# A change to a kernel

A Trainium2 kernel in raw Bass. Each change is traced through the code before it is run; then its result is given, and at the end why.

## The inputs

The reference program's inputs, by name, type and shape:

~~~text
x: float32 [3125, 256]
src: int32 [103125]
dst: int32 [103125]
edge_attr_8: float32 [103125, 8]
edge_weight: float32 [103125]
L0_gnn_Wq: float32 [256, 256]
L0_gnn_Wk: float32 [256, 256]
L0_gnn_Wv: float32 [256, 256]
L0_gnn_Wo: float32 [256, 256]
L0_ffn_router_w1: float32 [256, 128]
L0_ffn_router_b1: float32 [128]
L0_ffn_router_w2: float32 [128, 6]
L0_ffn_router_b2: float32 [6]
L0_ffn_expert_w1: float32 [6, 256, 256]
L0_ffn_expert_b1: float32 [6, 256]
L0_ffn_expert_w2: float32 [6, 256, 256]
L0_ffn_expert_b2: float32 [6, 256]
L0_ffn_expert_w3: float32 [6, 256, 256]
L0_ffn_expert_b3: float32 [6, 256]
L1_gnn_weight: float32 [256, 256]
L1_gnn_attn_l: float32 [4, 64]
L1_gnn_attn_r: float32 [4, 64]
L1_ffn_Wr: float32 [256, 8]
L1_ffn_br: float32 [8]
L1_ffn_W1: float32 [8, 256, 256]
L1_ffn_b1: float32 [8, 256]
L1_ffn_g1: float32 [8, 256]
L1_ffn_be1: float32 [8, 256]
L1_ffn_m1: float32 [8, 256]
L1_ffn_v1: float32 [8, 256]
L1_ffn_W2: float32 [8, 256, 256]
L1_ffn_b2: float32 [8, 256]
L1_ffn_g2: float32 [8, 256]
L1_ffn_be2: float32 [8, 256]
L1_ffn_m2: float32 [8, 256]
L1_ffn_v2: float32 [8, 256]
L1_ffn_Wo: float32 [8, 256, 256]
L1_ffn_bo: float32 [8, 256]
L2_gnn_W: float32 [2, 128, 256]
L2_gnn_b: float32 [2, 128]
L2_gnn_a: float32 [2, 256]
L2_ffn_weight: float32 [256, 256]
L2_ffn_bias: float32 [256]
L3_gnn_W: float32 [256, 256]
L3_gnn_b: float32 [256]
L3_ffn_gamma: float32 [256]
L3_ffn_beta: float32 [256]
L3_ffn_Wr: float32 [256, 8]
L3_ffn_br: float32 [8]
L3_ffn_W1: float32 [8, 256, 512]
L3_ffn_b1: float32 [8, 512]
L3_ffn_W2: float32 [8, 512, 256]
L3_ffn_b2: float32 [8, 256]
~~~

## The kernel

This version passes the check below. Parts that the changes do not touch are left out, as marked.

~~~python
# ... lines 1 to 6 stand in the diff
ALU = mybir.AluOpType
ACT = mybir.ActivationFunctionType
AX = mybir.AxisListType
P = 128
N = 3125
F = 256
E = 103125
TILES = -(-N // P)
NP = TILES * P
GROUP = 5
GROUPS = TILES // GROUP
# ... lines 18 to 22 left out
    def sb(self, name, shape, dt=fp32):
        return self.ctx.enter_context(self.nc.sbuf_tensor(f"{self.name}_{name}", shape, dt))
    def ps(self, name, shape, dt=fp32):
        return self.ctx.enter_context(self.nc.psum_tensor(f"{self.name}_{name}", shape, dt))
    def sem(self, name):
        self.sems.append(self.nc.alloc_semaphore(f"{self.name}_{name}"))
        return self.sems[-1]
# ... lines 30 to 32 left out
def rows(dram, g, n):
    return dram[bass.ds(g * n, n), :].rearrange("(t p) d -> p t d", p=P)
# ... lines 35 to 38 left out
def projection_phase(nc, name, ident_dram, a_dram, w_drams, out_drams, res_dram=None, bias_dram=None,
                     dots=(), beside=None, normalize=None, kept=None, rows_to=None, numbers=None, ahead=()):
# ... lines 41 to 46 left out
        ident = s.sb("ident", [P, P])
        w = s.sb("w", [P, 2, row])
        bias = s.sb("bias", [P, row]) if bias_dram is not None else None
# ... lines 50 to 52 left out
        stats = s.sb("stats", [P, GROUP, 6])
        mv = s.sb("mv", [P, GROUP, 2])
        std = s.sb("std", [P, GROUP])
        rstd = s.sb("rstd", [P, GROUP])
        epsb = s.sb("epsb", [P, 1])
        xn = [s.sb(f"xn{v}", [P, GROUP, F]) for v in range(2)]
# ... lines 59 to 62 left out
        po = [s.ps(f"po{i}", [P, 1024]) for i in range(2)]
# ... lines 64 to 72 left out
        eps_set = s.sem("eps_set")
        a_loaded = [s.sem(f"a_loaded{g}") for g in range(GROUPS)]
        res_loaded = s.sem("res_loaded")
        var_ready = s.sem("var_ready")
        std_ready = s.sem("std_ready")
        xn_ready = s.sem("xn_ready")
        turned = s.sem("turned")
        xT_ready = s.sem("xT_ready")
# ... lines 81 to 85 left out
        gather_rows, normalize_group = normalize(s, a_loaded) if normalize else (None, None)
        def tiles_of(g):
            return slice(g * GROUP, (g + 1) * GROUP)
# ... lines 89 to 138 left out
                def deviation(g):
                    if g < GROUPS and not normalize:
                        act.wait_ge(var_ready, g + 1)
                        act.activation(std[:], mv[:, :, 1], ACT.Sqrt, bias=epsb[:, 0:1]).then_inc(std_ready, 1)
# ... lines 143 to 168 left out
                def product(g, t):
                    at = g * GROUP + t
                    if at >= 2:
                        pe.wait_ge(tile_out, at - 1)
                    for n0, n1 in cuts:
                        for k in range(2):
                            last = nc.tensor.matmul(po[at % 2][:, n0:n1], xT[g % 2][:, t, k, :], w[:, k, n0:n1],
                                                    start=(k == 0), stop=(k == 1))
                    last.then_inc(product_ready, 1)
# ... lines 178 to 220 left out
                def measure(g):
                    if kept is None:
                        dve.wait_ge(a_loaded[g], 16)
                    for t in range(GROUP):
                        dve.bn_stats(stats[:, t, :], a[:, g * GROUP + t, :])
                    dve.drain()
                    for t in range(GROUP):
                        last = dve.bn_aggr(mv[:, t, :], stats[:, t, :])
                    last.then_inc(var_ready, 1)
                def scale(g):
                    if g >= 2:
                        dve.wait_ge(turned, g - 1)
                    if normalize:
                        normalize_group(dve, g, xn[g % 2], xn_ready)
                        return
                    dve.wait_ge(std_ready, g + 1)
                    dve.reciprocal(rstd[:], std[:])
                    dve.drain()
                    for t in range(GROUP):
                        last = dve.tensor_scalar(xn[g % 2][:, t, :], a[:, g * GROUP + t, :], mv[:, t, 0:1], rstd[:, t:t + 1],
                                                 ALU.subtract, ALU.mult)
                    last.then_inc(xn_ready, 1)
                def take(g, t):
                    at = g * GROUP + t
                    dve.wait_ge(product_ready, at + 1)
                    if t == 0 and g >= 2 and rows_to is None:
                        dve.wait_ge(stored[g % 2], 16 * len(out_drams) * (g // 2))
                    src, to = po[at % 2][:, 0:row], og[g % 2][:, t, :] if rows_to is None else rows_to[:, at, :]
                    if bias is None and res is not None and res_dram is not None:
                        dve.tensor_tensor(to, src, res[:, at, :], ALU.add).then_inc(tile_out, 1)
                    elif bias is None:
                        dve.tensor_copy(to, src).then_inc(tile_out, 1)
                    elif res_dram is not None:
                        dve.tensor_tensor(to, src, bias[:], ALU.add)
                        dve.drain()
                        dve.tensor_tensor(to, to, res[:, at, :], ALU.add).then_inc(tile_out, 1)
                    else:
                        dve.tensor_tensor(to, src, bias[:], ALU.add).then_inc(tile_out, 1)
                def prepare(g):
                    if not normalize:
                        measure(g)
                    scale(g)
# ... lines 263 to 283 left out
    Ex, _, H = w1.shape
    MB = H // P
    halves = [(0, 3), (3, GROUP)]
# ... lines 287 to 294 left out
        ident = s.sb("ident", [P, P])
# ... lines 296 to 304 left out
        epsb = s.sb("epsb", [P, 2])
# ... lines 306 to 311 left out
        stats = s.sb("stats", [P, GROUP, 6])
        mv = s.sb("mv", [P, GROUP, 2])
        std = s.sb("std", [P, GROUP])
        rstd = s.sb("rstd", [P, GROUP])
        xn = s.sb("xn", [P, GROUP, F])
        all_xT = s.sb("all_xT", [P, 2, NP])
# ... lines 318 to 327 left out
        pA = s.ps("pA", [P, 4, 512])
# ... lines 329 to 332 left out
        weights_loaded = [s.sem(f"weights_loaded{e}") for e in range(Ex)]
        bias_loaded = s.sem("bias_loaded")
        pool_set = s.sem("pool_set")
# ... lines 336 to 340 left out
        var_ready = s.sem("var_ready")
        std_ready = s.sem("std_ready")
        xn_ready = s.sem("xn_ready")
        turned = s.sem("turned")
        xT_ready = s.sem("xT_ready")
        logits_ready = s.sem("logits_ready")
# ... lines 347 to 360 left out
        loads = [(ident[:], ident_dram), (rw[:], router[0].rearrange("(k p) n -> p k n", p=P)), (rb[:], across(router[1], Ex))]
# ... lines 362 to 364 left out
        def tiles_of(g):
            return slice(g * GROUP, (g + 1) * GROUP)
# ... lines 367 to 399 left out
                def deviation(g):
                    act.wait_ge(var_ready, g + 1)
                    act.activation(std[:], mv[:, :, 1], ACT.Sqrt, bias=epsb[:, 0:1]).then_inc(std_ready, 1)
                def copy_turned(i):
                    act.wait_ge(turned, i + 1)
                    act.activation(all_xT[:, :, i * P:(i + 1) * P], turned_in(i).rearrange("p (k n) -> p k n", k=2),
                                   ACT.Copy).then_inc(xT_ready, 1)
                def exponentials(g):
                    act.wait_ge(shifted, g + 1)
                    act.activation(ex[:], z2[:], ACT.Exp).then_inc(exp_ready, 1)
                def hidden(g, e, layer):
                    j = HID * g + made(e, layer, 0) - MB
                    for t0, t1 in halves:
                        for m in range(MB):
                            act.wait_ge(hidden_product, j + 1)
                            act.activation((h1, h2)[layer][:, m, t0 * P:t1 * P], pA[:, j % 4, 0:(t1 - t0) * P],
                                           hidden_act[layer][0], bias=hb[layer][:, e, m:m + 1],
                                           scale=hs[layer][:, e, m:m + 1]).then_inc(hidden_ready, 1)
                            j += 1
# ... lines 419 to 640 left out
PAIR = 2 * P
REGION = NP + PAIR
SLABS = 3
# ... lines 644 to 650 stand in the diff
    KC = 2 if deep else MB
    HID = MB + 2 * deep
    BLOCKS = TILES + Ex
    routed = len(router) == 4
    cuts = [0, 5, 10, 15, 20, 23, 25] if slab else [0, 5, 10, 15, 20, 25]
    parts = list(zip(cuts, cuts[1:]))
    PARTS = len(parts)
    norms = 2 if inner_norm else 1
    exps = 2 if gate == "softmax_top2_softmax" else 1
    with ExitStack() as ctx:
# ... lines 661 to 666 stand in the diff
            wa = s.sb("wa", [P, Ex, 2, H])
# ... lines 668 to 672 left out
        ones = s.sb("ones", [P, P])
# ... lines 674 to 680 left out
        if routed:
            if not kept:
                rw1 = s.sb("rw1", [P, 2, P])
                rb1 = s.sb("rb1", [P, 1])
                rw2 = s.sb("rw2", [P, Ex])
            rh = s.sb("rh", [P, GROUP * P])
# ... lines 687 to 691 left out
        epsb = s.sb("epsb", [P, 1])
# ... lines 693 to 699 stand in the diff
        rstd = s.sb("rstd", [P, GROUP])
        all_xT = s.sb("all_xT", [P, 2, GROUP * P])
        steps = s.sb("steps", [P, Ex, Ex], i32)
        prior = s.sb("prior", [P, Ex, Ex])
# ... lines 704 to 712 left out
        region = s.sb("region", [P, Ex], i32)
        regionf = s.sb("regionf", [P, Ex])
        offset = s.sb("offset", [P, GROUP + 1, Ex])
        spot_all = s.sb("spot", [P, GROUP, Ex])
        place = s.sb("place", [P, 2, TILES])
# ... lines 718 to 724 left out
        count = s.sb("count", [P, BLOCKS + 1], i32)
        countf = s.sb("countf", [P, BLOCKS + 1])
# ... lines 727 to 735 left out
        xs = s.sb("xs", [P, 2, ROW])
# ... lines 737 to 752 left out
        pA = [s.ps(f"pA{j}", [P, 512]) for j in range(4)]
# ... lines 754 to 759 stand in the diff
        late_loaded = [s.sem(f"late_loaded{e}") for e in range(Ex)]
# ... lines 761 to 767 left out
        cells_cleared = s.sem("cells_cleared")
# ... lines 769 to 774 stand in the diff
        turned = s.sem("turned")
        xT_ready = s.sem("xT_ready")
        router_hidden = s.sem("router_hidden")
        router_act = s.sem("router_act")
        logits_ready = s.sem("logits_ready")
# ... lines 780 to 784 left out
        place_ready = s.sem("place_ready")
# ... lines 786 to 799 left out
        consts = [(ident[:], ident_dram), (earlier[:], before_dram), (rb[:], across(router[-1], Ex))]
# ... lines 801 to 805 left out
        if inner_norm:
            consts += [(gamma[:], across(inner_norm[0], F)), (beta[:], across(inner_norm[1], F))]
        weights = [(wa[:, e], w1[e].rearrange("(k p) n -> p k n", p=P)) for e in range(Ex)]
        weights += [(wb[:, e], w2[e].rearrange("(k p) n -> p k n", p=P)) for e in range(Ex)] if deep else []
# ... lines 810 to 818 stand in the diff
            return parts[i][1] - parts[i][0]
        def halves(i):
            n = size(i)
            return ((0, 3), (3, n)) if n > 3 else ((0, n),)
        HALVES = [sum(len(halves(j)) for j in range(i)) for i in range(PARTS + 1)]
        def blocks_of(eng, run, loaded=None):
            for e in range(Ex):
                if loaded:
                    eng.wait_ge(loaded[e], 16)
# ... lines 828 to 832 left out
        def clear_rows(eng, experts):
            eng.wait_ge(zero_set, 1)
            eng.wait_ge(rows_counted, 1)
            for e in experts:
                n = eng.value_load(rows_of[0:1, e:e + 1], min_val=0, max_val=NP)
                eng.dma_start(sorted_dram[bass.ds(n + e * REGION, PAIR), :].rearrange("(a p) n -> p a n", p=P),
                              zero[:].rearrange("p (a n) -> p a n", a=1).to_broadcast([P, 2, ROW])).then_inc(cleared, 16)
        def block_total(eng):
            return eng.value_load(total[0:1, 0:1], min_val=1, max_val=BLOCKS)
        with nc.Block() as block:
            @block.sync
            def _(sp):
                def store_base(g):
                    sp.dma_start(rows(out_dram, g, GROUP * P), x[:, tiles_of(g), :]).then_inc(base_stored, 16)
                def load_slab(j):
                    if j >= SLABS:
                        sp.wait_ge(slab_summed, j - SLABS + 1)
# ... lines 850 to 860 stand in the diff
                    load_slab(3)
                for to, of in weights:
                    sp.dma_start(to, of, allow_slow_non_contiguous=True).then_inc(weights_loaded, 16)
# ... lines 864 to 871 left out
                if not kept:
                    for e in range(Ex):
                        sp.dma_start(wc[:, e], w3[e].rearrange("(k p) n -> p k n", p=P)).then_inc(late_loaded[e], 16)
                if slab:
                    sp.wait_ge(base_ready, TILES)
# ... lines 877 to 883 stand in the diff
                    sp.wait_ge(pool_set, 1)
                    for late_rows in clear[1]:
                        sp.dma_start(late_rows.rearrange("(p n m) a -> p n (m a)", p=P, m=clear[0].shape[1]),
# ... lines 887 to 893 left out
                with sp.Fori(0, block_total(sp) + 1) as b:
# ... lines 895 to 897 left out
                    sp.dma_start(xs[:], sorted_dram[bass.ds(row, PAIR), :].rearrange("(a p) n -> p a n", p=P))\
# ... lines 899 to 906 stand in the diff
                    sp.wait_ge(cells_cleared, 16 * len(clear[1]))
# ... lines 908 to 913 stand in the diff
                pool.iota(steps[:], [[-1, Ex], [1, Ex]], base=0, channel_multiplier=0)
                pool.iota(region[:], [[REGION, Ex]], base=0, channel_multiplier=0)
                pool.iota(count[:], [[1, BLOCKS + 1]], base=0, channel_multiplier=0)
                pool.iota(nodes[:], [[-P, TILES]], base=NP - 1, channel_multiplier=-1)
                pool.iota(beyond[:], [[0, 1]], base=1, channel_multiplier=1, allow_small_or_imprecise_dtypes=True)
                pool.drain().then_inc(pool_set, 1)
# ... lines 920 to 942 left out
                wait_apart(scattered, 16 * 2 * TILES)
# ... lines 944 to 957 stand in the diff
                            act.wait_ge(var_ready, norms * step + i + 1)
                            act.activation(std[:, 0:n], mv[:, 0:n, 1], ACT.Sqrt, bias=epsb[:, 0:1]).then_inc(std_ready, 1)
                    if step > 0 and (not slab or step == PARTS - 2):
                        exponentials(step - 1)
                    if step < PARTS:
                        act.wait_ge(turned, step + 1)
                        if step > 0:
                            act.wait_ge(logits_ready, step)
# ... lines 966 to 979 left out
                def run(e, b):
                    for j in range(HID):
                        act.wait_ge(hidden_product, b * HID + (j + 1))
                        if j < MB:
                            to, bias = h1[:, j, :], ha[:, e, j:j + 1]
                        else:
                            to, bias = h2[:, j - MB, :], hb[:, e, j - MB:j - MB + 1]
                        act.activation(to, pA[j][:, 0:PAIR], act_1, bias=bias).then_inc(hidden_ready, 1)
                blocks_of(act, run)
            @block.tensor
# ... lines 990 to 1006 stand in the diff
                            for k in range(2):
# ... lines 1008 to 1018 stand in the diff
                            for k in range(2):
                                last = nc.tensor.matmul(logits, all_xT[:, k, t * P:(t + 1) * P], rw[:, k, :],
                                                        start=(k == 0), stop=(k == 1))
                    last.then_inc(logits_ready, 1)
                def count_group(g):
                    pe.wait_ge(best_ready, g + 1)
# ... lines 1025 to 1032 stand in the diff
                        pe.wait_ge(slab_loaded[j % SLABS], 16 * (j // SLABS))
# ... lines 1034 to 1041 left out
                if slab:
# ... lines 1043 to 1055 left out
                    count_group(PARTS - 2)
                    turn_group(PARTS - 1)
# ... lines 1058 to 1063 stand in the diff
                            turn_group(step)
                            route_group(step)
# ... lines 1066 to 1103 left out
            def _(dve):
                def norm(g):
# ... lines 1106 to 1108 left out
                    for i in range(norms):
# ... lines 1110 to 1122 left out
                        if i == 1:
                            dve.drain()
                            every = [P, n, F]
# ... lines 1126 to 1130 left out
                        last.then_inc(xn_ready, 1)
                        dve.drain()
                def choose(g):
                    mine, n = of_part(g), size(g)
                    wide, pairs = [P, n, Ex], [P, n, Ex, Ex]
                    z, z2, ex, top, both = (v[:, 0:n] for v in (z_all, z2_all, ex_all, top_all, both_all))
                    over, same, numbered = (v[:, 0:n] for v in (over_all, same_all, numbered_all))
# ... lines 1138 to 1144 stand in the diff
                        dve.tensor_reduce(top, z, AX.X, ALU.max)
                        dve.drain()
                        dve.tensor_tensor(z2, z, over_experts(top), ALU.subtract).then_inc(shifted, 1)
# ... lines 1148 to 1189 left out
                def put(g):
                    mine, n = of_part(g), size(g)
# ... lines 1192 to 1200 stand in the diff
                    if g == PARTS - 1:
# ... lines 1202 to 1213 left out
                def plan():
# ... lines 1215 to 1246 left out
                    dve.drain()
# ... lines 1248 to 1261 stand in the diff
                    dve.drain()
                    dve.scalar_tensor_tensor(x[:, j, :], value[:], 0.0, x[:, j, :], ALU.max, ALU.add)
                    dve.drain().then_inc(base_ready, 1)
                if slab:
                    dve.wait_ge(slab_bias_loaded, 16)
                    for j in range(TILES):
# ... lines 1268 to 1278 left out
                        elif j == TILES - 2:
                            choose(PARTS - 2)
                    norm(PARTS - 1)
# ... lines 1282 to 1287 stand in the diff
                            norm(step)
                        if step > 1:
# ... lines 1290 to 1293 left out
                def copy_turned(b):
                    dve.wait_ge(xs_turned, b + 2)
                    dve.tensor_copy(xT[:].rearrange("p k n -> p (k n)"), pX[:, 0:2 * PAIR]).then_inc(xs_ready, 1)
                    dve.tensor_copy(side[:], xs[:, :, F:ROW]).then_inc(xs_read, 1)
                    dve.drain()
# ... lines 1299 to 1328 left out
                if weights:
                    dve.wait_ge(weights_loaded, 16 * len(weights))
# ... lines 1331 to 1336 stand in the diff
    p = "L0_ffn_"
    Ex, _, H = a[p + "expert_w1"].shape
    x, ident, earlier = sb("x", [P, TILES, F]), sb("ident", [P, P]), sb("earlier", [P, P])
    wa, wb, wc = (sb(n, [P, Ex, 2, F]) for n in ("wa", "wb", "wc"))
    bc, ha, hb = sb("bc", [P, Ex, F]), sb("ha", [P, Ex, H // P]), sb("hb", [P, Ex, 2])
    rw1, rb1, rw2, rb = sb("rw1", [P, 2, P]), sb("rb1", [P, 1]), sb("rw2", [P, Ex]), sb("rb", [P, Ex])
    loads = [(ident[:], a["ident"]), (earlier[:], a["before"]), (rb[:], across(a[p + "router_b2"], Ex)),
             (rw1[:], a[p + "router_w1"].rearrange("(k p) n -> p k n", p=P)),
             (rb1[:], a[p + "router_b1"].rearrange("(p a) -> p a", a=1)), (rw2[:], a[p + "router_w2"])]
    loads += [(to[:, e], a[f"{p}expert_w{i}"][e].rearrange("(k p) n -> p k n", p=P))
              for i, to in ((1, wa), (2, wb), (3, wc)) for e in range(Ex)]
# ... lines 1348 to 1359 stand in the diff
                    [(ACT.Relu, *(a[p + n + str(i)] for n in ("b", "g", "be", "m", "v"))) for i in (1, 2)],
                    a[p + "W2"], a[p + "Wo"], a[p + "bo"], beside)
def ffn3(nc, a, x, slab, out, by_expert):
    p = "L3_ffn_"
    sparse_moe_phase(nc, "ffn3", a["ident"], a["before"], x, out, by_expert, (a[p + "Wr"], a[p + "br"]),
                     "top2_softmax", a[p + "W1"], ACT.Gelu, a[p + "b1"], None, None, a[p + "W2"], a[p + "b2"],
                     inner_norm=(a[p + "gamma"], a[p + "beta"]), slab=slab)
R = 8
SETS = 4
# ... lines 1369 to 1374 left out
BUCKETS = P
# ... lines 1376 to 1378 left out
STATE = MSG + HEADS
# ... lines 1380 to 1407 left out
        bias = edges[:].bitcast(fp32)[:, mine, :, 1:EDGE]
# ... lines 1409 to 1419 left out
        before = s.sb("before", [P, P])
        ones = s.sb("ones", [P, P])
# ... lines 1422 to 1450 left out
        offset = s.sb("offset", [P, BUCKETS])
# ... lines 1452 to 1460 left out
        ident = s.sb("ident", [P, P])
        w = s.sb("w", [P, 2, 3 * F])
        rows_in = [s.sb(f"rows_in{v}", [P, GROUP, F]) for v in range(2)]
        stats = s.sb("stats", [P, GROUP, 6])
        mv = s.sb("mv", [P, GROUP, 2])
        std = s.sb("std", [P, GROUP])
        rstd = s.sb("rstd", [P, GROUP])
        epsb = s.sb("epsb", [P, 1])
        xn = [s.sb(f"xn{v}", [P, GROUP, F]) for v in range(2)]
# ... lines 1470 to 1474 left out
        po = [s.ps(f"po{v}", [P, 1024]) for v in range(2)]
        ends_loaded = s.sem("ends_loaded")
        before_loaded = s.sem("before_loaded")
        pool_set = s.sem("pool_set")
# ... lines 1479 to 1484 left out
        place_ready = s.sem("place_ready")
# ... lines 1486 to 1493 left out
        var_ready = s.sem("var_ready")
        std_ready = s.sem("std_ready")
        xn_ready = s.sem("xn_ready")
        turned = s.sem("turned")
        xT_ready = s.sem("xT_ready")
# ... lines 1499 to 1504 left out
        def tiles_of(g):
            return slice(g * GROUP, (g + 1) * GROUP)
# ... lines 1507 to 1565 left out
                def copy_turned(g):
                    act.wait_ge(turned, g + 1)
                    if g >= 2:
                        act.wait_ge(product_ready, GROUP * (g - 1))
                    act.activation(xT[g % 2][:].rearrange("p t k n -> p (t k n)"), tp[:, 0:2 * GROUP * P],
                                   ACT.Copy).then_inc(xT_ready, 1)
                def take(g, t):
                    at = g * GROUP + t
                    act.wait_ge(product_ready, at + 1)
                    if t == 0 and g >= 2:
                        act.wait_ge(stored[g % 2], 32 * (g // 2))
                    to = og[g % 2][:, t, :].rearrange("p (h d) -> p h d", d=HD + 1)
                    act.activation(to[:, :, 0:HD], po[at % 2][:, 0:3 * F].rearrange("p (h d) -> p h d", d=HD),
                                   ACT.Copy).then_inc(tile_out, 1)
# ... lines 1580 to 1612 left out
                def product(g, t):
                    at = g * GROUP + t
                    if at >= 2:
                        pe.wait_ge(tile_out, at - 1)
                    for n0, n1 in ((0, 512), (512, 3 * F)):
                        for k in range(2):
                            last = nc.tensor.matmul(po[at % 2][:, n0:n1], xT[g % 2][:, t, k, :], w[:, k, n0:n1],
                                                    start=(k == 0), stop=(k == 1))
                    last.then_inc(product_ready, 1)
# ... lines 1622 to 1649 left out
                def measure(g):
                    dve.wait_ge(rows_loaded[g], 16)
                    for t in range(GROUP):
                        dve.bn_stats(stats[:, t, :], rows_in[g % 2][:, t, :])
                    dve.drain()
                    for t in range(GROUP):
                        last = dve.bn_aggr(mv[:, t, :], stats[:, t, :])
                    last.then_inc(var_ready, 1)
                def scale(g):
                    if g >= 2:
                        dve.wait_ge(turned, g - 1)
                    dve.wait_ge(std_ready, g + 1)
                    dve.reciprocal(rstd[:], std[:])
                    dve.drain()
                    for t in range(GROUP):
                        last = dve.tensor_scalar(xn[g % 2][:, t, :], rows_in[g % 2][:, t, :], mv[:, t, 0:1], rstd[:, t:t + 1],
                                                 ALU.subtract, ALU.mult)
                    last.then_inc(xn_ready, 1)
                    dve.drain()
# ... lines 1669 to 1817 left out
        ident = s.sb("ident", [P, P])
# ... lines 1819 to 1969 left out
def overflow_phase(nc, name, perm, counts, edges_dram, kv_dram, q_dram, state_dram):
    with ExitStack() as ctx:
# ... lines 1972 to 1974 left out
        state = s.sb("state", [P, STATE])
# ... lines 1976 to 1985 left out
        weight = s.sb("weight", [P, 2, HEADS])
# ... lines 1987 to 2006 left out
        with nc.Block() as block:
# ... lines 2008 to 2040 left out
            def _(dve):
# ... lines 2042 to 2045 left out
                def tile(t, n, base):
# ... lines 2047 to 2056 left out
                    with dve.Fori(0, n * R) as i:
# ... lines 2058 to 2086 left out
                        dve.tensor_tensor(sums, sums, prod[:].rearrange("p (h d) -> p h d", h=HEADS), ALU.add)
# ... lines 2088 to 2095 stand in the diff
        for k in range(TILES):
            pool.indirect_dma_start(out=raw[:, k, :], out_offset=None, in_=state_dram[0:NP, :],
                                    in_offset=rows_at(place[:, k:k + 1])).then_inc(loaded[k // GROUP], 16)
    def normalize(dve, g, to, ready):
        if g == 0:
            dve.tensor_scalar(degree[:], natural[:, :, 1], 0.0, None, ALU.is_gt)
        dve.wait_ge(loaded[g], 16 * GROUP)
# ... lines 2103 to 2121 left out
    low, high, weight = slots[:, 0], slots[:, 1], slots[:, 2]
# ... lines 2123 to 2240 left out
        ident = s.sb("ident", [P, P])
# ... lines 2242 to 2257 left out
        pool_set = s.sem("pool_set")
# ... lines 2259 to 2300 left out
                def gather_rows(k):
                    if k < TILES:
                        for to, at in ((left, left_at), (right_rows, right_at)):
                            pool.indirect_dma_start(out=to[:, k, :], out_offset=None, in_=xt_dram,
                                                    in_offset=rows_at(at[:, k:k + 1])).then_inc(neighbours_loaded, 16)
# ... lines 2306 to 2400 left out
        weight = s.sb("weight", [P, 1])
# ... lines 2402 to 2516 left out
        x_loaded = s.sem("x_loaded")
# ... lines 2518 to 2658 left out
def build_program(nc, a, out):
    def dram(name, shape, dt=fp32):
        return nc.dram_tensor(name, shape, dt, kind="Internal").ap()
    ident = a["ident"]
    order = dram("order", (NP, 4), i32)
    kv, q = dram("kv", (NP, 2 * MSG)), dram("q", (NP, MSG))
    state = dram("state", ((TILES + 1) * P, STATE))
    xs = [a["x"]] + [dram(f"x{i}", (NP, F)) for i in range(1, 6)]
    xt = dram("xt", (NP, F + 8))
    by_expert = dram("by_expert", (8 * REGION, ROW))
# ... lines 2669 to 2672 left out
    with nc.sbuf_tensor("perm", [P, ALL_TILES, 4], i32) as perm, \
            nc.sbuf_tensor("counts", [1, ALL_TILES * 2], i32) as counts, \
            nc.sbuf_tensor("main_bodies", [P, TILES], fp32) as main_bodies, \
            nc.sbuf_tensor("place", [P, TILES], i32) as place, \
            nc.sbuf_tensor("natural", [P, TILES, 2], i32) as natural:
        with nc.sbuf_tensor("edges", [P, TILES, SLOTS, EDGE], i32) as edges, \
                nc.sbuf_tensor("scratch", [P, 3, BUCKETS, TILES], fp32) as scratch, \
                nc.sbuf_tensor("first", [P, ALL_BODIES], fp32) as first, \
                nc.sbuf_tensor("piece_of", [P, ALL_BODIES], i32) as piece_of, \
                nc.sbuf_tensor("tile_of", [P, ALL_BODIES], i32) as tile_of, \
                nc.sbuf_tensor("groups", [P, 1], i32) as groups:
# ... lines 2684 to 2689 left out
        late_rows = [t[DENSE * P * NP:TILES * P * NP, :] for t in tables]
        with nc.sbuf_tensor("cell_at", [P, 2, LATE, SLOTS], i32) as cell_at, \
# ... lines 2692 to 2700 stand in the diff
                    projection_phase(nc, "xt", ident, xs[2], [a["L1_gnn_weight"]], [xt],
# ... lines 2702 to 2708 left out
        with nc.sbuf_tensor("h", [P, TILES, F + 4], fp32) as h, nc.sbuf_tensor("number", [P, 2, NP], fp32) as number:
# ... lines 2710 to 2712 left out
    with nc.sbuf_tensor("x6", [P, TILES, F], fp32) as x6, nc.sbuf_tensor("hw", [P, TILES, F], fp32) as hw, \
            nc.sbuf_tensor("slabs", [P, SLABS, TILES * P], fp32) as slabs:
# ... lines 2715 to 2761 left out
~~~

## The check

Each version is built for the chip and then run in the instruction-level simulator with its race detector on. The run must end, and the outputs must be finite and agree with the reference within bounds. A version can fail by a data race, a semaphore race, a deadlock, NaN or inf, wrong values, a read of memory that it has not written, or a refusal by the build. The simulator fills memory that was never written with NaN and refuses most reads of bytes that still belong to an earlier tile.

## Change 1, to the kernel above

~~~diff
--- before.py
+++ after.py
@@ -1,6 +1,7 @@
 import concourse.bass as bass
 from concourse import mybir
 from contextlib import ExitStack
+from dataclasses import dataclass
 fp32 = mybir.dt.float32
 i32 = mybir.dt.int32
 bf16 = mybir.dt.bfloat16
@@ -644,7 +645,7 @@
 ROW = F + 4
 TARGET_ROW, CHOICE, AHEAD, SHARE = F, F + 1, F + 2, F + 3
 def sparse_moe_phase(nc, name, ident_dram, before_dram, x_dram, out_dram, sorted_dram, router, gate, w1, act_1, b1,
-                     w2, b2, w3, b3, inner_norm=None, slab=None, clear=None, kept=None):
+                     w2, b2, w3, b3, inner_norm=None, slab=None, clear=None, kept=None, project=None):
     Ex, _, H = w1.shape
     MB = H // P
     deep = w2 is not None
@@ -661,6 +662,10 @@
         s = Scope(nc, ctx, name)
         if kept:
             x, ident, earlier, wa, wb, wc, bc, ha, hb, rw1, rb1, rw2, rb = kept
+            raw = s.sb("raw", [P, TILES, STATE])
+            ow = s.sb("ow", [P, 2, F])
+            oxn = [s.sb(f"oxn{v}", [P, GROUP, F]) for v in range(2)]
+            oxT = [s.sb(f"oxT{v}", [P, GROUP, 2, P]) for v in range(2)]
         else:
             ident = s.sb("ident", [P, P])
             earlier = s.sb("earlier", [P, P])
@@ -693,7 +698,10 @@
         zero = s.sb("zero", [P, ROW])
         if not slab and not kept:
             x = s.sb("x", [P, TILES, F])
-        xn = s.sb("xn", [P, TILES, ROW])
+        if kept:
+            xn = raw[:].rearrange("p t d -> p (t d)")[:, 0:TILES * ROW].rearrange("p (t d) -> p t d", d=ROW)
+        else:
+            xn = s.sb("xn", [P, TILES, ROW])
         stats = s.sb("stats", [P, GROUP, 6])
         mv = s.sb("mv", [P, GROUP, 2])
         std = s.sb("std", [P, GROUP])
@@ -754,6 +762,13 @@
         pX = s.ps("pX", [P, 3 * 512])
         pS = s.ps("pS", [P, 512])
         x_loaded = [s.sem(f"x_loaded{g}") for g in range(GROUPS)]
+        projection_loaded = s.sem("projection_loaded")
+        raw_loaded = [s.sem(f"raw_loaded{g}") for g in range(GROUPS)]
+        oxn_ready = s.sem("oxn_ready")
+        oxn_turned = s.sem("oxn_turned")
+        oxT_ready = s.sem("oxT_ready")
+        projected = s.sem("projected")
+        x_ready = s.sem("x_ready")
         const_loaded = s.sem("const_loaded")
         weights_loaded = s.sem("weights_loaded")
         weights_used = s.sem("weights_used")
@@ -769,6 +784,7 @@
         all_added = s.sem("all_added")
         xs_read = s.sem("xs_read")
         pool_set = s.sem("pool_set")
+        eps_set = s.sem("eps_set")
         var_ready = s.sem("var_ready")
         std_ready = s.sem("std_ready")
         xn_ready = s.sem("xn_ready")
@@ -810,9 +826,17 @@
         weights += [(bc[:].rearrange("p e f -> p (e f)"), across(b3.rearrange("e f -> (e f)"), Ex * F))]
         weights += [(ha[:], b1)] + ([(hb[:], b2)] if deep else [])
         if kept:
-            consts, weights = [], []
+            consts, weights = project.loads[:6], project.loads[6:]
+            gather_rows, normalize_rows = project.rows(s, raw, raw_loaded)
+            po = [pA[3][:, 0:F], pS[:, 0:F]]
         def tiles_of(g):
             return slice(g * GROUP, (g + 1) * GROUP)
+        def logits_of(g):
+            at = g % 2 * 64 if kept else 0
+            return (pA[2] if kept else pA[2 + g % 2])[:, at:at + size(g) * Ex]
+        def counts_of(g, every):
+            at = 128 + every * 128 if kept else every * 256
+            return (pA[2] if kept else pS)[:, at:at + size(g) * Ex]
         def of_part(i):
             return slice(*parts[i])
         def size(i):
@@ -850,11 +874,14 @@
                     sp.dma_start(slabs[:, j % SLABS, :], weight_slabs[j, :, :]).then_inc(slab_loaded[j % SLABS], 16)
                 if slab:
                     sp.dma_start(slab_bc[:], across(slab_bias, F)).then_inc(slab_bias_loaded, 16)
-                elif not kept:
+                elif kept:
+                    sp.dma_start(x[:, tiles_of(0), :], rows(x_dram, 0, GROUP * P)).then_inc(x_loaded[0], 16)
+                    sp.dma_start(ow[:], project.weight.rearrange("(k p) n -> p k n", p=P)).then_inc(projection_loaded, 16)
+                else:
                     sp.dma_start(x[:, tiles_of(0), :], rows(x_dram, 0, GROUP * P)).then_inc(x_loaded[0], 16)
                 for to, of in consts:
                     sp.dma_start(to, of, allow_slow_non_contiguous=True).then_inc(const_loaded, 16)
-                if not slab and not kept:
+                if not slab:
                     for g in range(1, GROUPS):
                         sp.dma_start(x[:, tiles_of(g), :], rows(x_dram, g, GROUP * P)).then_inc(x_loaded[g], 16)
                 if slab:
@@ -877,7 +904,9 @@
                     store_base(GROUPS - 1)
                 else:
                     for g in range(GROUPS):
-                        if not kept:
+                        if kept:
+                            sp.wait_ge(x_ready, GROUP * (g + 1))
+                        else:
                             sp.wait_ge(x_loaded[g], 16)
                         store_base(g)
                 if clear:
@@ -899,8 +928,8 @@
                         .then_inc(xs_loaded, 16)
                 sp.wait_ge(base_stored, 16 * GROUPS)
                 sp.wait_ge(all_added, 1)
+                sp.wait_ge(weights_loaded, 16 * len(weights))
                 if not kept:
-                    sp.wait_ge(weights_loaded, 16 * len(weights))
                     for e in range(Ex):
                         sp.wait_ge(late_loaded[e], 16)
                 if clear:
@@ -908,6 +937,9 @@
             @block.gpsimd
             def _(pool):
                 pool.memset(epsb[:], EPS)
+                if kept:
+                    pool.drain().then_inc(eps_set, 1)
+                    gather_rows(pool)
                 pool.memset(ones[:], 1.0)
                 if clear:
                     pool.memset(clear[0][:], 0.0)
@@ -944,14 +976,50 @@
                 pool.sem_inc(all_added, 1)
             @block.scalar
             def _(act):
-                act.wait_ge(pool_set, 1)
+                if not kept:
+                    act.wait_ge(pool_set, 1)
                 if consts:
                     act.wait_ge(const_loaded, 16 * len(consts))
+                if kept:
+                    act.wait_ge(eps_set, 1)
                 def exponentials(g):
                     for i in range(exps):
                         act.wait_ge(shifted, exps * g + i + 1)
                         act.activation(ex_all[:, 0:size(g)], z2_all[:, 0:size(g)], ACT.Exp).then_inc(exp_ready, 1)
-                for step in range(PARTS + 1):
+                def copy_projected(g):
+                    act.wait_ge(oxn_turned, g + 1)
+                    if g >= 2:
+                        act.wait_ge(projected, GROUP * (g - 1))
+                    act.activation(oxT[g % 2][:].rearrange("p t k n -> p (t k n)"), pX[:, 0:2 * GROUP * P],
+                                   ACT.Copy).then_inc(oxT_ready, 1)
+                def deviation(g):
+                    act.wait_ge(var_ready, g + 1)
+                    act.activation(std[:], mv[:, :, 1], ACT.Sqrt, bias=epsb[:, 0:1]).then_inc(std_ready, 1)
+                def copy_turned(g):
+                    act.wait_ge(turned, g + 1)
+                    if g > 0:
+                        act.wait_ge(logits_ready, g)
+                    act.activation(all_xT[:].rearrange("p k (t n) -> p t k n", n=P),
+                                   pX[:, 0:2 * GROUP * P].rearrange("p (t k n) -> p t k n", k=2, n=P),
+                                   ACT.Copy).then_inc(xT_ready, 1)
+                def hidden(g):
+                    for i, (t0, t1) in enumerate(halves(g)):
+                        act.wait_ge(router_hidden, HALVES[g] + i + 1)
+                        act.activation(rh[:, t0 * P:t1 * P], pA[i][:, 0:(t1 - t0) * P], ACT.Relu,
+                                       bias=rb1[:, 0:1]).then_inc(router_act, 1)
+                if kept:
+                    copy_projected(0)
+                    for g in range(GROUPS + 1):
+                        if g > 0:
+                            copy_turned(g - 1)
+                            hidden(g - 1)
+                        if g + 1 < GROUPS:
+                            copy_projected(g + 1)
+                        if g < GROUPS:
+                            deviation(g)
+                        if g > 0:
+                            exponentials(g - 1)
+                for step in range(0 if kept else PARTS + 1):
                     if step < PARTS:
                         n = size(step)
                         for i in range(norms):
@@ -990,17 +1058,20 @@
             def _(pe):
                 if not slab and consts:
                     pe.wait_ge(const_loaded, 16 * len(consts))
-                pe.wait_ge(pool_set, 1)
+                if not kept:
+                    pe.wait_ge(pool_set, 1)
                 def turn_group(g):
                     pe.wait_ge(xn_ready, norms * g + norms)
-                    if g > 0:
+                    if kept:
+                        pe.wait_ge(oxT_ready, min(g + 2, GROUPS))
+                    elif g > 0:
                         pe.wait_ge(xT_ready, g)
                     for t in range(size(g)):
                         for k in range(2):
                             c = (t * 2 + k) * P
                             last = nc.tensor.transpose(pX[:, c:c + P], xn[:, parts[g][0] + t, k * P:(k + 1) * P], ident[:])
                     last.then_inc(turned, 1)
-                def route_group(g):
+                def hide_group(g):
                     pe.wait_ge(xT_ready, g + 1)
                     if routed:
                         for i, (t0, t1) in enumerate(halves(g)):
@@ -1008,11 +1079,17 @@
                                 last = nc.tensor.matmul(pA[i][:, 0:(t1 - t0) * P], rw1[:, k, :],
                                                         all_xT[:, k, t0 * P:t1 * P], start=(k == 0), stop=(k == 1))
                             last.then_inc(router_hidden, 1)
+                def route_group(g):
+                    if not kept:
+                        hide_group(g)
+                    if routed:
                         pe.wait_ge(router_act, HALVES[g + 1])
-                    if g > 1:
+                    if kept and g > 0:
+                        pe.wait_ge(place_ready, g)
+                    elif g > 1:
                         pe.wait_ge(logits_read, g - 1)
                     for t in range(size(g)):
-                        logits = pA[2 + g % 2][:, t * Ex:(t + 1) * Ex]
+                        logits = logits_of(g)[:, t * Ex:(t + 1) * Ex]
                         if routed:
                             last = nc.tensor.matmul(logits, rh[:, t * P:(t + 1) * P], rw2[:], start=True, stop=True)
                         else:
@@ -1025,8 +1102,8 @@
                     if g > 0:
                         pe.wait_ge(place_ready, g)
                     pairs = both[:, 0:size(g), :].rearrange("p t e -> p (t e)")
-                    nc.tensor.matmul(pS[:, 0:size(g) * Ex], earlier[:], pairs, start=True, stop=True)
-                    nc.tensor.matmul(pS[:, 256:256 + size(g) * Ex], ones[:], pairs, start=True, stop=True)\
+                    nc.tensor.matmul(counts_of(g, 0), earlier[:], pairs, start=True, stop=True)
+                    nc.tensor.matmul(counts_of(g, 1), ones[:], pairs, start=True, stop=True)\
                         .then_inc(prefix_ready, 1)
                 def sum_slab(j, between=None):
                     if j >= SLABS:
@@ -1058,6 +1135,49 @@
                     route_group(PARTS - 1)
                     count_group(PARTS - 1)
                     pe.wait_ge(value_ready, TILES)
+                elif kept:
+                    def turn_projected(g):
+                        pe.wait_ge(oxn_ready, g + 1)
+                        if g > 0:
+                            pe.wait_ge(oxT_ready, g)
+                        if g > 1:
+                            pe.wait_ge(xT_ready, g - 1)
+                        for t in range(GROUP):
+                            for k in range(2):
+                                c = (t * 2 + k) * P
+                                last = nc.tensor.transpose(pX[:, c:c + P], oxn[g % 2][:, t, k * P:(k + 1) * P], ident[:])
+                        last.then_inc(oxn_turned, 1)
+                    def product(g, t):
+                        at = g * GROUP + t
+                        if t == 0:
+                            pe.wait_ge(oxT_ready, g + 1)
+                        if at >= 2:
+                            pe.wait_ge(x_ready, at - 1)
+                        for k in range(2):
+                            last = nc.tensor.matmul(po[at % 2], oxT[g % 2][:, t, k, :], ow[:, k, :], start=(k == 0), stop=(k == 1))
+                        last.then_inc(projected, 1)
+                    pe.wait_ge(projection_loaded, 16)
+                    turn_projected(0)
+                    for g in range(GROUPS + 1):
+                        if g < GROUPS:
+                            product(g, 0)
+                            product(g, 1)
+                        if g > 0:
+                            turn_group(g - 1)
+                        if g < GROUPS:
+                            product(g, 2)
+                        if g > 0:
+                            hide_group(g - 1)
+                        if g < GROUPS:
+                            product(g, 3)
+                            product(g, 4)
+                        if g + 1 < GROUPS:
+                            turn_projected(g + 1)
+                        if g > 0:
+                            route_group(g - 1)
+                            if g == 1:
+                                pe.wait_ge(pool_set, 1)
+                            count_group(g - 1)
                 else:
                     for step in range(PARTS + 1):
                         if step < PARTS:
@@ -1138,7 +1258,7 @@
                     def over_experts(v):
                         return v.rearrange("p (t a) -> p t a", a=1).to_broadcast(wide)
                     dve.wait_ge(logits_ready, g + 1)
-                    dve.tensor_tensor(z, pA[2 + g % 2][:, 0:n * Ex].rearrange("p (t e) -> p t e", e=Ex),
+                    dve.tensor_tensor(z, logits_of(g).rearrange("p (t e) -> p t e", e=Ex),
                                       rb[:].rearrange("p (a e) -> p a e", a=1).to_broadcast(wide), ALU.add).then_inc(logits_read, 1)
                     dve.drain()
                     for i in range(exps):
@@ -1192,9 +1312,9 @@
                     spot = spot_all[:, 0:n]
                     dve.wait_ge(prefix_ready, g + 1)
                     for t in range(n):
-                        dve.tensor_tensor(offset[:, t + 1, :], offset[:, t, :], pS[:, 256 + t * Ex:256 + (t + 1) * Ex], ALU.add)
-                        dve.drain()
-                    dve.tensor_tensor(spot, offset[:, 0:n, :], pS[:, 0:n * Ex].rearrange("p (t e) -> p t e", e=Ex),
+                        dve.tensor_tensor(offset[:, t + 1, :], offset[:, t, :], counts_of(g, 1)[:, t * Ex:(t + 1) * Ex], ALU.add)
+                        dve.drain()
+                    dve.tensor_tensor(spot, offset[:, 0:n, :], counts_of(g, 0).rearrange("p (t e) -> p t e", e=Ex),
                                       ALU.add)
                     dve.drain()
                     dve.tensor_copy(offset[:, 0, :], offset[:, n, :])
@@ -1248,14 +1368,17 @@
                     dve.tensor_copy(row_of[:], used[:])
                     dve.drain().then_inc(plan_ready, 1)
                 dve.memset(zero[:], 0.0).then_inc(zero_set, 1)
+                def set_constants():
+                    dve.wait_ge(pool_set, 1)
+                    dve.tensor_scalar(prior[:], steps[:], 0.0, None, ALU.is_lt)
+                    dve.tensor_copy(regionf[:], region[:])
+                    dve.tensor_copy(countf[:], count[:])
+                    dve.tensor_copy(offset[:, 0, :], region[:])
+                    dve.drain()
                 if consts:
                     dve.wait_ge(const_loaded, 16 * len(consts))
-                dve.wait_ge(pool_set, 1)
-                dve.tensor_scalar(prior[:], steps[:], 0.0, None, ALU.is_lt)
-                dve.tensor_copy(regionf[:], region[:])
-                dve.tensor_copy(countf[:], count[:])
-                dve.tensor_copy(offset[:, 0, :], region[:])
-                dve.drain()
+                if not kept:
+                    set_constants()
                 def take_slab(j):
                     dve.wait_ge(slab_summed, j + 1)
                     dve.tensor_tensor(value[:], pA[j % 2][:, 0:F], slab_bc[:], ALU.add).then_inc(value_ready, 1)
@@ -1282,6 +1405,50 @@
                     put(PARTS - 2)
                     choose(PARTS - 1)
                     put(PARTS - 1)
+                elif kept:
+                    def prepare(g):
+                        if g >= 2:
+                            dve.wait_ge(oxn_turned, g - 1)
+                        normalize_rows(dve, g, oxn[g % 2], oxn_ready)
+                    def take(g, t):
+                        at = g * GROUP + t
+                        dve.wait_ge(projected, at + 1)
+                        dve.tensor_tensor(x[:, at, :], po[at % 2], x[:, at, :], ALU.add).then_inc(x_ready, 1)
+                    def measure(g, t):
+                        dve.bn_stats(stats[:, t, :], x[:, g * GROUP + t, :])
+                    def scale(g):
+                        dve.wait_ge(std_ready, g + 1)
+                        dve.reciprocal(rstd[:], std[:])
+                        dve.drain()
+                        for t in range(GROUP):
+                            last = dve.tensor_scalar(xn[:, g * GROUP + t, 0:F], x[:, g * GROUP + t, :], mv[:, t, 0:1],
+                                                     rstd[:, t:t + 1], ALU.subtract, ALU.mult)
+                        last.then_inc(xn_ready, 1)
+                        dve.drain()
+                    prepare(0)
+                    prepare(1)
+                    for g in range(GROUPS + 1):
+                        if g < GROUPS:
+                            dve.wait_ge(x_loaded[g], 16)
+                            for t in range(GROUP):
+                                take(g, t)
+                                if t > 0:
+                                    measure(g, t - 1)
+                            dve.drain()
+                            measure(g, GROUP - 1)
+                            if g + 2 < GROUPS:
+                                prepare(g + 2)
+                            dve.drain()
+                            for t in range(GROUP):
+                                last = dve.bn_aggr(mv[:, t, :], stats[:, t, :])
+                            last.then_inc(var_ready, 1)
+                        if g == 1:
+                            set_constants()
+                        if g > 0:
+                            choose(g - 1)
+                            put(g - 1)
+                        if g < GROUPS:
+                            scale(g)
                 else:
                     for step in range(PARTS + 2):
                         if step < PARTS:
@@ -1331,6 +1498,11 @@
                 copy_turned(0)
                 blocks_of(dve, run)
                 share_out(block_total(dve))
+@dataclass
+class Projection:
+    loads: list
+    weight: object
+    rows: object
 def first_experts(nc, a, ctx):
     def sb(name, shape):
         return ctx.enter_context(nc.sbuf_tensor(f"ffn0_{name}", shape, fp32))
@@ -1348,12 +1520,12 @@
     loads += [(bc[:].rearrange("p e f -> p (e f)"), across(a[p + "expert_b3"].rearrange("e f -> (e f)"), Ex * F)),
               (ha[:], a[p + "expert_b1"]), (hb[:], a[p + "expert_b2"])]
     return (x, ident, earlier, wa, wb, wc[:], bc, ha, hb, rw1, rb1, rw2, rb), loads
-def ffn0(nc, a, kept, out, by_expert, clear):
+def ffn0(nc, a, project, kept, x, out, by_expert, clear):
     p = "L0_ffn_"
-    sparse_moe_phase(nc, "ffn0", a["ident"], a["before"], None, out, by_expert[0:6 * REGION, :],
+    sparse_moe_phase(nc, "ffn0", a["ident"], a["before"], x, out, by_expert[0:6 * REGION, :],
                      (a[p + "router_w1"], a[p + "router_b1"], a[p + "router_w2"], a[p + "router_b2"]),
                      "softmax_top2_softmax", a[p + "expert_w1"], ACT.Relu, a[p + "expert_b1"],
-                     a[p + "expert_w2"], a[p + "expert_b2"], a[p + "expert_w3"], a[p + "expert_b3"], clear=clear, kept=kept)
+                     a[p + "expert_w2"], a[p + "expert_b2"], a[p + "expert_w3"], a[p + "expert_b3"], clear=clear, kept=kept, project=project)
 def ffn1(nc, a, left, right, x, out, beside):
     p = "L1_ffn_"
     dense_moe_phase(nc, "ffn1", a["ident"], left, right, x, out, (a[p + "Wr"], a[p + "br"]), a[p + "W1"],
@@ -2088,8 +2260,7 @@
                         dve.drain()
                     dve.drain().then_inc(tile_done, 1)
                 slots(dve, tile)
-def own_rows(nc, s, loaded, state_dram, place, natural):
-    raw = s.sb("raw", [P, TILES, STATE])
+def own_rows(nc, s, raw, loaded, state_dram, place, natural):
     degree = s.sb("degree", [P, TILES])
     inv = s.sb("inv", [P, GROUP, HEADS])
     def gather(pool):
@@ -2692,9 +2863,9 @@
                 nc.sbuf_tensor("cell_of", [P, 2, LATE, SLOTS], fp32) as cell_of:
             with nc.sbuf_tensor("zeros", [P, 640], fp32) as zeros, ExitStack() as early:
                 kept, loads = first_experts(nc, a, early)
-                projection_phase(nc, "wo", ident, None, [a["L0_gnn_Wo"]], [], res_dram=xs[0], rows_to=kept[0], ahead=loads,
-                                 normalize=lambda s, loaded: own_rows(nc, s, loaded, state, place, natural))
-                ffn0(nc, a, kept, xs[2], by_expert, (zeros, late_rows))
+                project = Projection(loads, a["L0_gnn_Wo"],
+                                     lambda s, raw, loaded: own_rows(nc, s, raw, loaded, state, place, natural))
+                ffn0(nc, a, project, kept, xs[0], xs[2], by_expert, (zeros, late_rows))
             with nc.sbuf_tensor("left", [P, TILES, F + 8], fp32) as left, \
                     nc.sbuf_tensor("right", [P, TILES, F + 8], fp32) as right:
                 with nc.sbuf_tensor("slots", [P, 3, SLOT_TILES, SLOTS], fp32) as slots:
~~~

### Trace

1. Hunks in order.
   - Import of `dataclass` and the `project=None` argument.
   - Kept tensors: `raw [P,25,STATE]`, `ow`, `oxn[2]`, `oxT[2]`. `xn` becomes a view of the first 25*260 words per partition of `raw`.
   - New semaphores: `projection_loaded`, `raw_loaded[5]`, `oxn_ready`, `oxn_turned`, `oxT_ready`, `projected`, `x_ready`, `eps_set`.
   - `consts`/`weights` are split at 6, and `po` is placed in `pA[3]` and `pS`. `logits_of`/`counts_of` move into `pA[2]` when kept.
   - SP loads `x` and `ow`, stores after `x_ready`, and waits for `weights_loaded` at the tail.
   - Pool sets `eps_set` early, then gathers. ACT, PE and DVE get kept schedules.
   - `Projection`, `own_rows` with `raw` passed in, and removal of the "wo" phase.

2. Does `xn` fit in `raw`? `og` holds 3*HEADS*(HD+1) columns, matching `kv` plus `q` = 3*MSG, so MSG = F+HEADS and STATE = F+2*HEADS. One or two heads would give 258 or 260; `inv` and the per-head view imply several, but the HEADS line is left out. At 8 heads STATE is 272 and the view ends at 6500 of 6800 words.

3. Does `scale(g)` overwrite raw rows still wanted? Group 0 writes words 0..1300, while raw group 0 is 0..1360. Group 2 writes 2600..3900, while raw group 3 starts at 4080. Group 4 ends at 6500. Each write lies in raw groups <= g. `prepare(g)` waited `loaded[g], 16 * GROUP` = 80 and read them on DVE before `scale(g)`, with drains between. Gathers in flight target later groups, so the alias is safe.

4. Are all loads counted? `loads` begins ident, earlier, rb, rw1, rb1, rw2, so six consts give 96. The remainder is 18 expert matrices plus bc, ha, hb = 21, giving 336. DVE waits `16 * len(weights)` under `if weights`. PE's matching wait is in left-out lines. `ow` is [128,2,256] from a 256-row weight, and PE waits `projection_loaded, 16` before any product. `x` groups 0 to 4 each get one load into their own semaphore, and DVE waits 16 before `take`.

5. PE's pX chain: project-turn 0, project-turn 1, turn 0, project-turn 2, turn 1, and so on.
   - `turn_projected(1)` waits `oxT_ready` 1, the copy of 0.
   - `turn_group(0)` waits `min(2,5)` = 2, the copy of 1.
   - `turn_projected(2)` waits `xT_ready` 1.
   - Middle trip: `turn_group(2)` waits `oxT_ready` 4; `turn_projected(4)` waits `xT_ready` 3.
   - Last: `turn_group(3)` waits 5. `turn_group(4)` follows `hide_group(3)`, which waited `xT_ready` 4.
   Every overwrite of pX follows ACT's previous read.

6. Product banks: at=0 goes to `pA[3]`, at=1 to `pS`. at=2 waits `x_ready` 1, so take 0 has finished; at=12 waits 11; at=24 waits 23. The bank is free each time, and DVE reads the other one at most. Router hidden uses `pA[0]`/`pA[1]` only, since 5 tiles make two halves. The counts have left `pS`.

7. Can PE write `pA[2]` during a DVE read? Logits occupy 0..30 or 64..94, counts 128..158 and 256..286. `count_group(g)` waits `best_ready` g+1, after choose has read the logits. `route_group(g)` for g>0 waits `place_ready` g, after put of g-1. The increment line is left out; the passing `count_group` already used that wait to guard its overwrite of the counts. A start flag clears bits over the bank, as the Trainium skill's PSUM page says. Each logit and count is one complete matmul here, so no partial sum is open.

8. SBUF reuse. `copy_projected(2)` waits `projected` 5, freeing `oxT[0]`; `copy_projected(4)` waits 15. `prepare(2)` waits `oxn_turned` 1; `prepare(4)` waits 3. `copy_turned(g)` waits `logits_ready` g, so both `all_xT` and `rh` of g-1 have been read. `mv` and `std` are rewritten only after `scale` of the previous group took `std_ready`. `hide_group(g)` follows `router_act, HALVES[g]`, hence `pA[0:2]` is free.

9. Deadlock, first trip. DVE prepares 0 and 1; PE turns 0; ACT copies 0; products 0..4 alternate with takes. PE turns projected 1, and ACT copies it before `deviation(0)`. DVE prepares 2 (`oxn_turned` 1 is met) and raises `var_ready` 1; ACT answers; `scale(0)` gives `xn_ready` 1. Trip 1: PE does products 5 and 6, turn 0, product 7, hide 0, products 8 and 9, project-turn 2 (`oxn_ready` 3 is met), route 0. ACT does turned 0, hidden 0, projected 2, deviation 1, exponentials 0. DVE does takes, prepare 3, `var_ready` 2, choose 0, put 0, scale 1. No request precedes its supplier. Trip 4 has no prepare, and trip 5 needs `xn_ready` 5. SP stores wait 5, 10, ..., 25, with every x and weight load already issued. No cycle appears.

10. Pool constants. ACT uses `epsb` after `eps_set`, raised by a drain. `ones` is first read in `count_group(0)`, preceded by PE's `pool_set` wait. DVE calls `set_constants` before `choose(0)`, so `offset`, `prior` and `regionf` have writers. The removed early waits are covered.

11. Same-engine read after write on DVE: `take(g,t)` writes `x[:, at]`, then `take(g,t+1)` runs, then `measure(g,t)` reads it. Does anything order them? The wait `projected, at + 1` proves only takes up to at-2, so no semaphore closes it. The Trainium skill's VectorE page measures staleness between consecutive ops and says one intervening DVE op removes it. Exactly one full 256-column `take` intervenes for t=0..3, and the last tile has an explicit `dve.drain()`. `bn_aggr` has a drain as well. On that ground the data are good, though a stricter detector could object.

12. Legality. `take` has one PSUM input and one SBUF input, both on partition 0. `copy_turned` has equal [128,5,2,128] views with fp32 output. Pool touches no PSUM. PSUM totals 4+3+1 = 8 banks, unchanged. SBUF gains about 23 KiB net (`ow` 2, `oxn` 10, `oxT` 10, and `raw` over the old `xn` about 1.2). The whole sum cannot be formed from the printed shapes, but the removed phase held `raw` and like buffers beside the same kept weights.

13. Unkept callers: `logits_of` returns the old `pA[2 + g % 2]`, `counts_of` the old `pS` offsets, and `route_group` calls `hide_group` first, so their order is unchanged.

14. No certain fault is found. The riskiest new access is `measure(g, t - 1)` after `take(g, t)`, held by the intervening op and the drain for the last tile. The alias of `xn` on `raw` is held by `prepare` preceding `scale`. The forecast is a pass, with a data race on `x` as the leading alternative and space as the next.

Verdict before the run: it passes the check (chance of passing: 71 in 100).

### Result

The version failed with a data race.

~~~text
RaceCondition: Single-core race (core 0)
READ(ffn0_x) without proper synchronization with prior op WRITE(ffn0_x) which is DVE instruction #934, but this READ is only synchronized with DVE instructions through #933.
Prior Instruction I-3973 : DVE TensorTensor wait:S[ffn0_projected]>=1 out=[dt.float32@ffn0_x_set:[[6400, 128], [1, 256]]] in=[dt.float32@ffn0_pA3_set:[[512, 128], [1, 256]], dt.float32@ffn0_x_set:[[6400, 128], [1, 256]]] op=AluOpType.add  update:S[ffn0_x_ready]++1
Current Instruction I-3976 : DVE BNStats out=[dt.float32@ffn0_stats_set:[[30, 128], [1, 6]]] in=[dt.float32@ffn0_x_set:[[6400, 128], [1, 256]]] 
~~~

## Trying a fix

Step 11 found this fault: the reader, BNStats I-3976, is `measure(0, 0)`, and the writer, TensorTensor I-3973 (DVE #934, `projected` >= 1), is `take(0, 0)`. The read is ordered only through #933. One intervening `take` is no synchronization here; each early measurement needs a drain before it.

~~~diff
--- before.py
+++ after.py
@@ -1434,4 +1434,5 @@
                                 take(g, t)
                                 if t > 0:
+                                    dve.drain()
                                     measure(g, t - 1)
                             dve.drain()
~~~

The drain finishes `take(g, t - 1)` and `take(g, t)` before BNStats reads the earlier tile, for t = 1 to 4; the last tile already has its drain. It adds 20 drains over five groups, no semaphore count and no space, and `take` has raised `x_ready` already, so no deadlock follows. The remaining risk is a later fault that the first hid, likely in left-out parts of `normalize_rows`, `choose` or the use of the late-loaded weights. Chance of passing: 77 in 100.

The patched version passed the check.

The run confirms that a drain before each of the four early measurements of a group removes the race, and that no second fault shows in the check; the patched version was not run on a chip. The patch cures the fault. Placed after `take(g, t)`, each drain also finishes that newer take, whose tile `measure(g, t - 1)` does not read. The guess at faults in left-out parts was not borne out.

## Why change 1 failed

The rule that decides the case comes from the message and the passing run: one DVE op between a DVE write and a later DVE read of it does not satisfy the checker, and a drain between them does. Before the change, the rows were written in the separate "wo" phase, ahead of the phase that measured them.

Harm on a chip is not settled. The Trainium skill's VectorE page reports that one intervening DVE op removed the staleness it measured, and one op stands here; this pair was not run.

The trace in hindsight. Step 11 went wrong. It found the right pair and showed that `projected` proves takes only up to at-2. It then closed the question with "one intervening DVE op removes it". That is a measurement on particular ops on a chip, and the forecast let it stand for the race detector too, although steps 11 and 14 name that risk. The same page says that AWS's compiler treats a same-engine read-after-write as needing a semaphore.

The printed code pointed the same way. `measure` and `scale` in the passing kernel put `dve.drain()` between a DVE write and its reader. In the old `measure`, every `bn_stats` result has four other DVE compute ops between it and its `bn_aggr`, and the code still drains. In the new loop only `measure(g, GROUP - 1)` had such a drain. Step 14 repeated the mistake by calling this access held.

Step 9 also says that trip 4 has no prepare. With `if g + 2 < GROUPS` and five groups, trip 3 has none either, which does not change the finding.

To carry over. When a change interleaves DVE producers and consumers of one buffer, find a drain or a semaphore chain that reaches each write before its DVE read, and do not let an intervening DVE op stand in for it under the race detector.
